# First batch norm's column sums moved from VectorE to TensorE through a shared helper, and the attention one-hots kept as fp32 and turned with a PE transpose

A Trainium2 kernel in raw Bass, reviewed for correctness before it was run.

## The reference

~~~python
import numpy as np
import jax
import jax.numpy as jnp
def _softmax(x, axis=-1):
    return jax.nn.softmax(x, axis=axis)
def _gelu(x):
    return jax.nn.gelu(x, approximate=True)
def _silu(x):
    return jax.nn.silu(x)
def _sigmoid(x):
    return jax.nn.sigmoid(x)
def _layernorm(x, axis=-1, eps=1e-05):
    m = jnp.mean(x, axis=axis, keepdims=True)
    v = jnp.var(x, axis=axis, keepdims=True)
    return (x - m) / jnp.sqrt(v + eps)
def _scatter_add(tgt, idx, src, axis=0):
    return tgt.at[idx].add(src)
def _segment_sum(src, seg, n):
    return jax.ops.segment_sum(src, seg, n)
kernel_name = 'mk_gnn_preln_d2_gnn_r8_095f28'
def setup_inputs(seed: int=0):
    np.random.seed(seed)
    _w = jnp.asarray
    def _rec_inputs():
        import jax
        import jax.numpy as jnp
        _gk = jax.random.key(seed)
        x = -0.0002117 + 1 * jax.random.normal(jax.random.fold_in(_gk, 1), (6250, 512), jnp.float32)
        src = jax.random.randint(jax.random.fold_in(_gk, 2), (100000,), 0, 6250, jnp.int32)
        dst = jax.random.randint(jax.random.fold_in(_gk, 3), (100000,), 0, 6250, jnp.int32)
        _o = jnp.argsort(dst, stable=True)
        src = src[_o]
        dst = dst[_o]
        return (x, src, dst)
    x, src, dst = _rec_inputs()
    def _L0_gnn_setup():
        import jax, jax.numpy as jnp
        import numpy as np
        N_NODES = 6250
        N_EDGES = 100000
        D_IN = 512
        D_OUT = 512
        EPS = 1e-05
        key = jax.random.key(seed)
        k1, k2, k3, k4, k5 = jax.random.split(key, 5)
        x = jax.random.normal(k1, (N_NODES, D_IN), dtype=jnp.float32)
        edge_index = jax.random.randint(k2, (2, N_EDGES), 0, N_NODES, dtype=jnp.int64)
        s = 1.0 / np.sqrt(D_IN)
        W_l = jax.random.uniform(k3, (D_OUT, D_IN), jnp.float32, -s, s)
        b_l = jnp.zeros((D_OUT,), jnp.float32)
        W_r = jax.random.uniform(k4, (D_OUT, D_IN), jnp.float32, -s, s)
        gamma = jnp.ones((D_OUT,), jnp.float32)
        beta = jnp.zeros((D_OUT,), jnp.float32)
        return {'x': x, 'edge_index': edge_index, 'W_l': W_l, 'b_l': b_l, 'W_r': W_r, 'gamma': gamma, 'beta': beta}
    _L0_gnn_all = _L0_gnn_setup()
    _L0_gnn_in = {k: v for k, v in _L0_gnn_all.items() if k in ('W_l', 'b_l', 'W_r', 'gamma', 'beta')}
    del _L0_gnn_all
    def _L1_gnn_setup():
        import jax, jax.numpy as jnp
        import numpy as np
        N_NODES = 5000
        N_EDGES = 80000
        DIM_H = 512
        N_HEADS = 8
        D_HEAD = DIM_H // N_HEADS
        def _exphormer_attn(x, edge_index, Wq, Wk, Wv):
            N, D = x.shape
            H, d = (N_HEADS, D_HEAD)
            Q = (x @ Wq).reshape(N, H, d)
            K = (x @ Wk).reshape(N, H, d)
            V = (x @ Wv).reshape(N, H, d)
            src, dst = (edge_index[0], edge_index[1])
            scale = np.float32(1.0 / np.sqrt(d))
            score = jnp.einsum('ehd,ehd->eh', K[src], Q[dst]) * scale
            score = jnp.exp(jnp.clip(score, -5.0, 5.0))[..., None]
            msg = V[src] * score
            wV = jax.ops.segment_sum(msg, dst, num_segments=N)
            Z = jax.ops.segment_sum(score, dst, num_segments=N)
            return (wV / (Z + 1e-06)).reshape(N, D)
        key = jax.random.key(seed)
        ks = jax.random.split(key, 8)
        x = jax.random.normal(ks[0], (N_NODES, DIM_H), dtype=jnp.float32)
        edge_index = jax.random.randint(ks[1], (2, N_EDGES), 0, N_NODES, dtype=jnp.int32)
        virt_h = jax.random.normal(ks[2], (1, DIM_H), dtype=jnp.float32)
        virt_edge_index = jnp.zeros((2, 1), dtype=jnp.int32)
        s = 1.0 / np.sqrt(DIM_H)
        Wq = jax.random.normal(ks[3], (DIM_H, DIM_H), dtype=jnp.float32) * s
        Wk = jax.random.normal(ks[4], (DIM_H, DIM_H), dtype=jnp.float32) * s
        Wv = jax.random.normal(ks[5], (DIM_H, DIM_H), dtype=jnp.float32) * s
        bn_gamma = jnp.ones((DIM_H,), dtype=jnp.float32)
        bn_beta = jnp.zeros((DIM_H,), dtype=jnp.float32)
        return {'x': x, 'edge_index': edge_index, 'virt_h': virt_h, 'virt_edge_index': virt_edge_index, 'Wq': Wq, 'Wk': Wk, 'Wv': Wv, 'bn_gamma': bn_gamma, 'bn_beta': bn_beta}
    _L1_gnn_all = _L1_gnn_setup()
    _L1_gnn_in = {k: v for k, v in _L1_gnn_all.items() if k in ('virt_h', 'virt_edge_index', 'Wq', 'Wk', 'Wv', 'bn_gamma', 'bn_beta')}
    del _L1_gnn_all
    return {'x': x, 'src': src, 'dst': dst, 'L0_gnn_W_l': _L0_gnn_in['W_l'], 'L0_gnn_b_l': _L0_gnn_in['b_l'], 'L0_gnn_W_r': _L0_gnn_in['W_r'], 'L0_gnn_gamma': _L0_gnn_in['gamma'], 'L0_gnn_beta': _L0_gnn_in['beta'], 'L1_gnn_virt_h': _L1_gnn_in['virt_h'], 'L1_gnn_virt_edge_index': _L1_gnn_in['virt_edge_index'], 'L1_gnn_Wq': _L1_gnn_in['Wq'], 'L1_gnn_Wk': _L1_gnn_in['Wk'], 'L1_gnn_Wv': _L1_gnn_in['Wv'], 'L1_gnn_bn_gamma': _L1_gnn_in['bn_gamma'], 'L1_gnn_bn_beta': _L1_gnn_in['bn_beta']}
def reference(x, src, dst, L0_gnn_W_l, L0_gnn_b_l, L0_gnn_W_r, L0_gnn_gamma, L0_gnn_beta, L1_gnn_virt_h, L1_gnn_virt_edge_index, L1_gnn_Wq, L1_gnn_Wk, L1_gnn_Wv, L1_gnn_bn_gamma, L1_gnn_bn_beta):
    import jax
    import jax.numpy as jnp
    def _L0_gnn_ref(x, edge_index, W_l, b_l, W_r, gamma, beta):
        import jax, jax.numpy as jnp
        import numpy as np
        N_NODES = 6250
        N_EDGES = 100000
        D_IN = 512
        D_OUT = 512
        EPS = 1e-05
        N = x.shape[0]
        src = edge_index[0]
        dst = edge_index[1]
        agg = jax.ops.segment_sum(x[src], dst, num_segments=N)
        deg = jax.ops.segment_sum(jnp.ones_like(dst, jnp.float32), dst, num_segments=N)
        mean_nb = agg / jnp.maximum(deg, 1.0)[:, None]
        h = mean_nb @ W_l.T + b_l + x @ W_r.T
        h = jax.nn.relu(h)
        mu = jnp.mean(h, axis=0)
        var = jnp.mean((h - mu) ** 2, axis=0)
        out = (h - mu) * jax.lax.rsqrt(var + EPS) * gamma + beta
        return out
    def _L1_gnn_ref(x, edge_index, virt_h, virt_edge_index, Wq, Wk, Wv, bn_gamma, bn_beta):
        import jax, jax.numpy as jnp
        import numpy as np
        N_NODES = 5000
        N_EDGES = 80000
        DIM_H = 512
        N_HEADS = 8
        D_HEAD = DIM_H // N_HEADS
        def _exphormer_attn(x, edge_index, Wq, Wk, Wv):
            N, D = x.shape
            H, d = (N_HEADS, D_HEAD)
            Q = (x @ Wq).reshape(N, H, d)
            K = (x @ Wk).reshape(N, H, d)
            V = (x @ Wv).reshape(N, H, d)
            src, dst = (edge_index[0], edge_index[1])
            scale = np.float32(1.0 / np.sqrt(d))
            score = jnp.einsum('ehd,ehd->eh', K[src], Q[dst]) * scale
            score = jnp.exp(jnp.clip(score, -5.0, 5.0))[..., None]
            msg = V[src] * score
            wV = jax.ops.segment_sum(msg, dst, num_segments=N)
            Z = jax.ops.segment_sum(score, dst, num_segments=N)
            return (wV / (Z + 1e-06)).reshape(N, D)
        h_attn = _exphormer_attn(x, edge_index, Wq, Wk, Wv)
        h = x + h_attn
        mean = jnp.mean(h, axis=0)
        var = jnp.mean(jnp.square(h - mean), axis=0)
        return (h - mean) * jax.lax.rsqrt(var + 1e-05) * bn_gamma + bn_beta
    edge_index = jnp.stack([src, dst])
    h = jnp.maximum(_layernorm(x, axis=-1), 0.0)
    x = x + _L0_gnn_ref(h, edge_index, L0_gnn_W_l, L0_gnn_b_l, L0_gnn_W_r, L0_gnn_gamma, L0_gnn_beta)
    h = jnp.maximum(_layernorm(x, axis=-1), 0.0)
    x = x + _L1_gnn_ref(h, edge_index, L1_gnn_virt_h, L1_gnn_virt_edge_index, L1_gnn_Wq, L1_gnn_Wk, L1_gnn_Wv, L1_gnn_bn_gamma, L1_gnn_bn_beta)
    return x
_drawn_inputs = setup_inputs
def setup_inputs(seed=0):
    import zlib
    import numpy as np
    out = dict(_drawn_inputs(seed))
    spreads = {'L0_gnn_b_l': (0.0, 0.1),
     'L0_gnn_gamma': (1.0, 0.2),
     'L0_gnn_beta': (0.0, 0.1),
     'L1_gnn_bn_gamma': (1.0, 0.2),
     'L1_gnn_bn_beta': (0.0, 0.1)}
    factors = {}
    for name, (base, spread) in spreads.items():
        noise = np.random.default_rng([zlib.crc32(name.encode()), seed]).standard_normal(out[name].shape)
        drawn = base * np.exp(spread * noise) if base else spread * noise
        out[name] = jnp.asarray(drawn.astype(out[name].dtype))
    for name, factor in factors.items():
        out[name] = (out[name] * factor).astype(out[name].dtype)
    return out
~~~

## The kernel before

This version passed the check below.

Parts that the change does not touch are left out, as marked.

~~~python
from contextlib import ExitStack
import concourse.bass as bass
from concourse import mybir
F32 = mybir.dt.float32
F32R = mybir.dt.float32r
I32 = mybir.dt.int32
I16 = mybir.dt.int16
ALU = mybir.AluOpType
ACT = mybir.ActivationFunctionType
AX = mybir.AxisListType.X
ds = bass.ds
P = 128
EPS = 1e-5
HEADS = 8
def build(nc, x, src, dst, W_l, b_l, W_r, gamma0, beta0, Wq, Wk, Wv, gamma1, beta1, out):
    N, D = x.shape
    E = src.shape[0]
    DH = D // HEADS
    KC = D // P
    WINDOWS = -(-N // P)
    LAST = N - (WINDOWS - 1) * P
    WIDTH = D + HEADS
    G = 2
    GE = G * P
    GROUPS = -(-E // GE)
    U = 8
    H = 2
    ITERS = -(-(GROUPS + WINDOWS - 1) // U)
    STEPS = ITERS * U
    TCH = -(-(STEPS + U) // P)
    TS = TCH * P
    TAIL = (GROUPS + 1) * GE - E
    OUTSIDE = 1 << 14
    PAIRS = WINDOWS // 2
    NB = 4
    FOURS = WINDOWS // NB
    QB = 4
    assert WINDOWS * WIDTH < 1 << 15 and N <= OUTSIDE and WINDOWS == 2 * PAIRS + 1 == NB * FOURS + 1 and TS <= 512 and GROUPS <= 512 and D == 512
    src_pad = nc.dram_tensor("src_pad", (GROUPS + 1, GE), I32).ap()
    dst_pad = nc.dram_tensor("dst_pad", (GROUPS + 1, GE), I32).ap()
    y_d = nc.dram_tensor("y_d", (WINDOWS * P, D), F32).ap()
    z_d = nc.dram_tensor("z_d", (WINDOWS * P, D), F32).ap()
    h1_d = nc.dram_tensor("h1_d", (WINDOWS * P, D), F32).ap()
    x1_d = nc.dram_tensor("x1_d", (WINDOWS * P, D), F32).ap()
    kv_d = nc.dram_tensor("kv_d", (WINDOWS * P, 2 * D), F32).ap()
    q_d = nc.dram_tensor("q_d", (WINDOWS * P, 2 * D), F32).ap()
    def sb(ctx, name, shape, dt=F32):
        return ctx.enter_context(nc.sbuf_tensor(name, shape, dt))
    def pb(ctx, name, shape):
        return ctx.enter_context(nc.psum_tensor(name, shape, F32))
    life = ExitStack()
    def sem(name):
        return life.enter_context(nc.semaphore(name))
    def sems(name, n):
        return [sem(f"{name}{k}") for k in range(n)]
    with life:
# ... lines 57 to 219 left out
        def dense(layer, given, A_bc=None, C_bc=None):
            M = len(given)
            tag = str(layer)
            with ExitStack() as ctx:
# ... lines 224 to 254 left out
                def _(block):
                    @block.sync
                    def _(sp):
# ... lines 258 to 261 left out
                        def keep(w, par):
                            sp.wait_ge(h_made, w + 1)
                            sp.dma_start(x1_d[ds(w * P, P), :], x1[:, par, :]).then_inc(kept[par], 16)
                            sp.dma_start(h1_d[ds(w * P, P), :], h[:, par, :]).then_inc(kept[par], 16)
                        def store(w, par):
                            sp.wait_ge(by_act, w + 1)
# ... lines 268 to 304 left out
                    if layer:
                        @block.gpsimd
                        def _(pool):
                            def shift(w, i, par):
                                pool.wait_ge(x_in[par], 16 * (i + 1))
                                nc.gpsimd.tensor_tensor(x_sb[:, par, :], x_sb[:, par, :], C_bc[:, :], ALU.add).then_inc(t_sum, 1)
                            with pool.Fori(0, PAIRS) as i:
                                for par in range(2):
# ... lines 313 to 315 left out
                    def _(dve):
# ... lines 317 to 328 left out
                        def statistics(w, i, par):
# ... lines 330 to 345 left out
                            then(nc.vector.bn_aggr(mv[:, :], st[:, :]), 4)
                            nc.vector.tensor_scalar(sd[:, :], mv[:, 1:2], EPS, None, ALU.add).then_inc(var_ready, 1)
                            dve.wait_ge(dev_ready, w + 1)
                            if later(w):
# ... lines 350 to 354 left out
                        def split_h(w, par):
                            if later(w):
                                dve.wait_ge(made, M * (w - 1))
                            part_low(w, ps_t[par][:, :], hT_lo[:, par, :], hT_hi[:, par, :], high, split)
                        def read(w, i, par):
                            dve.wait_ge(made, M * w + 2)
                            if later(w):
                                dve.wait_ge(stored[par], 32 * i)
                            if layer:
                                nc.vector.tensor_copy(o_sb[:, par, 0, :], ps_o[par][1][:, :])
                                dve.wait_ge(q_high, w + 1)
                                nc.vector.scalar_tensor_tensor(q_sb[:, par, 1, :], ps_o[par][0][:, :], DH ** -0.5,
                                                               q_sb[:, par, 0, :].bitcast(F32), ALU.mult, ALU.subtract).then_inc(by_dve, 1)
                            else:
                                nc.vector.tensor_tensor(o_sb[:, par, 1, :], ps_o[par][1][:, :], b_bc[:, :], ALU.add).then_inc(by_dve, 1)
                        statistics(0, 0, 0)
                        statistics(1, 0, 1)
# ... lines 372 to 388 left out
                    def _(act):
# ... lines 390 to 407 left out
                        def high_h(w, par):
                            act.wait_ge(turned, w + 1)
                            if later(w):
                                act.wait_ge(made, M * (w - 1))
                            nc.scalar.copy(hT_hi[:, par, :], ps_t[par][:, :]).then_inc(high, 1)
                        def read(w, i, par):
                            act.wait_ge(made, M * w + M if layer else M * w + 1)
                            if later(w):
                                act.wait_ge(stored[par], 32 * i)
# ... lines 417 to 440 left out
                    def _(pe):
                        if not layer:
                            for k in range(M):
                                pe.wait_ge(w_in, 16 * (k + 1))
                                for c in range(KC):
# ... lines 446 to 448 left out
                                    for o in range(KC):
                                        last = nc.tensor.transpose(ps_o[n % 2][0][:, o * P:(o + 1) * P],
                                                                   w_st[:, o, c * P:(c + 1) * P], ident[:, :])
                                    last.then_inc(w_turned, 1)
                            pe.wait_ge(b_in, 16)
                            nc.tensor.matmul(ps_o[0][1][:, :], ones[0:1, :], b_row[0:1, :], start=True, stop=True).then_inc(w_turned, 1)
                        def turn(w, par):
                            pe.wait_ge(h_made, w + 1)
                            if later(w):
                                pe.wait_ge(split, w - 1)
                            for c in range(KC):
                                last = nc.tensor.transpose(ps_t[par][:, c * P:(c + 1) * P], h[:, par, c * P:(c + 1) * P], ident[:, :])
                            last.then_inc(turned, 1)
                        def products(w, par):
                            pe.wait_ge(split, w + 1)
# ... lines 464 to 466 left out
                            for k in range(M):
                                for c in range(KC):
                                    hi, lo = (t[:, par, c * P:(c + 1) * P] for t in (hT_hi, hT_lo))
                                    for j, (a, b) in enumerate(((hi, w_hi), (hi, w_lo), (lo, w_hi))):
                                        last = nc.tensor.matmul(ps_o[par][k][:, :], a, b[:, k, c, :],
                                                                start=(c == 0 and j == 0), stop=(c == KC - 1 and j == 2))
                                last.then_inc(made, 1)
                        turn(0, 0)
                        pe.wait_ge(w_split, M * KC + (0 if layer else 1))
# ... lines 476 to 483 left out
        def aggregate():
            with ExitStack() as ctx:
# ... lines 486 to 495 left out
                def _(block):
                    @block.scalar
                    def _(act):
                        def stage(i, part):
                            nc.scalar.copy(idx[:, part, :], src_t[:, ds((i * U + part * H) * G, H * G)]).then_inc(staged, 1)
                        for part in range(U // H):
                            stage(0, part)
# ... lines 503 to 557 left out
                    def _(pe):
                        pe.sem_inc(ps_made, U)
                        with pe.Fori(0, ITERS) as i:
                            for u in range(U):
# ... lines 562 to 572 left out
                                for g in range(G):
                                    last = nc.tensor.matmul(psc[:, 0:2], hot[:, u, g, :], ones_r[:, :],
                                                            start=False, stop=(g == G - 1), skip_group_check=True)
                                last.then_inc(ps_made, 1)
        def load_values(engine, table, s, n, most):
            _, values = nc.values_load_multi_w_load_instructions(
                table[0:1, ds(s, n)], engines=[engine], min_val=0, max_val=most,
                skip_runtime_bounds_check_because="a step's window is one of 0..WINDOWS-1 by how the tables are made")
            return values
        def open_window(pe, pss, par, new):
            with pe.If(new):
                nc.tensor.matmul(pss[:, ds(par, D)], zero[0:1, 0:P], zero[0:1, :], start=True, stop=False, skip_group_check=True)
        def open_counts(pe, psc, new):
            with pe.If(new):
                nc.tensor.matmul(psc[:, 0:HEADS], zero[0:1, 0:P], zero[0:1, 0:HEADS], start=True, stop=False, skip_group_check=True)
        def flush_before(dve, pss, psc, width, s, new, ps_made, lead):
            with dve.If(new):
                [col] = load_values(mybir.EngineType.DVE, col_t, s - 1, 1, (WINDOWS - 1) * WIDTH)
                [par] = load_values(mybir.EngineType.DVE, par_t, s - 1, 1, D)
                dve.wait_ge(ps_made, s + lead)
                alone(dve)
                nc.vector.tensor_copy(sums[:, ds(col + D, width)], psc[:, 0:width])
                nc.vector.tensor_copy(sums[:, ds(col, D)], pss[:, ds(par, D)])
        def flush_last(pss, psc, width):
            par = (WINDOWS - 1) % 2 * D
            nc.vector.tensor_copy(window(WINDOWS - 1), pss[:, par:par + D])
            nc.vector.tensor_copy(sums[:, ds((WINDOWS - 1) * WIDTH + D, width)], psc[:, 0:width])
        def combine(S1, S2):
            with ExitStack() as ctx:
                z = sb(ctx, "z_sb", [P, NB, D])
                rd = sb(ctx, "rd", [P, WINDOWS])
                sq = sb(ctx, "sq", [P, NB, D])
                z_in, degrees, added_z, rect, squared, zero1, zero2, summed1, summed2 = (
                    sems("z_in", NB), sem("degrees"), sem("added_z"), sem("rect"), sem("squared"), sem("zero1"), sem("zero2"),
                    sem("summed1"), sem("summed2"))
                @nc_block()
                def _(block):
                    @block.sync
                    def _(sp):
                        def load(w, par):
                            sp.wait_ge(added_z, w + 1)
                            sp.dma_start(z[:, par, :], z_d[ds(w * P, P), :]).then_inc(z_in[par], 16)
                        with sp.Fori(0, FOURS) as i:
                            for par in range(NB):
                                load(NB * i + par, par)
                        load(WINDOWS - 1, 0)
                    @block.vector
                    def _(dve):
                        nc.vector.memset(S1[:, :], 0.0).then_inc(zero1, 1)
                        degree = sums[:, :].rearrange("p (w c) -> p w c", c=WIDTH)[:, :, D]
                        nc.vector.tensor_scalar(rd[:, :], degree, 1.0, None, ALU.max).then_inc(degrees, 1)
                        dve.wait_ge(degrees, 1)
                        nc.vector.reciprocal(rd[:, :], rd[:, :]).then_inc(degrees, 1)
                        dve.wait_ge(degrees, 2)
                        dve.wait_ge(zero1, 1)
                        spread = sums[:, :].rearrange("p (w c) -> p w c", c=WIDTH)[:, :, D + 1]
                        nc.vector.tensor_copy(spread, rd[:, :]).then_inc(degrees, 1)
                        dve.wait_ge(degrees, 3)
                        dve.sem_inc(added_z, NB)
                        def add_z(w, i, par):
                            dve.wait_ge(z_in[par], 16 * (i + 1))
                            alone(dve)
                            nc.vector.scalar_tensor_tensor(window(w), window(w), sums[:, ds(w * WIDTH + D + 1, 1)], z[:, par, :],
                                                           ALU.mult, ALU.add).then_inc(added_z, 1)
                        def add_h(w, n=P):
                            dve.wait_ge(rect, w + 1)
                            nc.vector.tensor_tensor(S1[0:n, :], S1[0:n, :], window(w)[0:n, :], ALU.add).then_inc(summed1, 1)
                            dve.wait_ge(summed1, w + 1)
                        for w in range(2):
                            add_z(w, 0, w)
                        with dve.Fori(0, FOURS - 1) as i:
                            for par in range(NB):
                                add_z(NB * i + par + 2, i + (par + 2) // NB, (par + 2) % NB)
                                add_h(NB * i + par)
                        for w in range(WINDOWS - 1 - NB, WINDOWS - 1):
                            if w + 2 < WINDOWS:
                                add_z(w + 2, (w + 2) // NB, (w + 2) % NB)
                            add_h(w)
                        add_h(WINDOWS - 1, LAST)
                    @block.scalar
                    def _(act):
                        def rectify(w):
                            act.wait_ge(added_z, w + NB + 1)
                            alone(act)
                            nc.scalar.activation(window(w), window(w), ACT.Relu).then_inc(rect, 1)
                        def square(w, i, par):
                            act.wait_ge(rect, w + 1)
                            if not isinstance(i, int) or i:
                                act.wait_ge(summed2, w - NB + 1)
                            alone(act)
                            nc.scalar.activation(sq[:, par, :], window(w), ACT.Square).then_inc(squared, 1)
                        rectify(0)
                        for w in range(NB):
# ... lines 666 to 673 left out
                    def _(pool):
                        nc.gpsimd.memset(S2[:, :], 0.0).then_inc(zero2, 1)
                        pool.wait_ge(zero2, 1)
                        def add_square(w, par, n=P):
                            pool.wait_ge(squared, w + 1)
                            nc.gpsimd.tensor_tensor(S2[0:n, :], S2[0:n, :], sq[0:n, par, :], ALU.add).then_inc(summed2, 1)
                            pool.wait_ge(summed2, w + 1)
                        with pool.Fori(0, FOURS) as i:
                            for par in range(NB):
                                add_square(NB * i + par, par)
                        add_square(WINDOWS - 1, 0, LAST)
        def batch_norm(tag, before, gamma, beta, after):
            with ExitStack() as ctx:
# ... lines 687 to 693 left out
                after(A_bc, C_bc)
        def coefficients(tag, gamma, beta, S1, S2, A_bc, C_bc):
            with ExitStack() as ctx:
                gb = sb(ctx, "gb" + tag, [1, 2, D])
# ... lines 698 to 702 left out
                def _(block):
# ... lines 704 to 708 left out
                    def _(pe):
                        nc.tensor.matmul(ps_s[0][:, :], ones[:, :], S1[:, :], start=True, stop=True).then_inc(tot, 1)
                        nc.tensor.matmul(ps_s[1][:, :], ones[:, :], S2[:, :], start=True, stop=True).then_inc(tot, 1)
                        pe.wait_ge(gb_in, 32)
                        for k in range(2):
                            nc.tensor.matmul(ps_s[2 + k][:, :], ones[0:1, :], gb[0:1, k, :], start=True, stop=True).then_inc(tot, 1)
                    @block.vector
                    def _(dve):
# ... lines 717 to 725 left out
                        then(nc.vector.scalar_tensor_tensor(var[:, :], ps_s[1][:, :], 1.0 / N, var[:, :], ALU.mult, ALU.subtract))
                        nc.vector.tensor_scalar(var[:, :], var[:, :], 0.0, EPS, ALU.max, ALU.add).then_inc(var_ready, 1)
                        dve.wait_ge(dev_ready, 1)
                        then(nc.vector.reciprocal(var[:, :], var[:, :]))
                        dve.wait_ge(tot, 4)
                        then(nc.vector.tensor_tensor(A_bc[:, :], ps_s[2][:, :], var[:, :], ALU.mult))
                        then(nc.vector.tensor_tensor(mu[:, :], mu[:, :], A_bc[:, :], ALU.mult))
                        then(nc.vector.tensor_tensor(C_bc[:, :], ps_s[3][:, :], mu[:, :], ALU.subtract))
                    @block.scalar
                    def _(act):
                        act.wait_ge(var_ready, 1)
                        nc.scalar.activation(var[:, :], var[:, :], ACT.Sqrt).then_inc(dev_ready, 1)
        def attend():
            def by_scalar(u):
                return 5
            with ExitStack() as ctx:
                kv = sb(ctx, "kv", [P, U, G, 2 * D])
                q = sb(ctx, "q", [P, QB * 2 * D], F32R)
                hot = sb(ctx, "hot1", [P, U, G, P], F32R)
                ident_r = sb(ctx, "ident_r", [P, P], F32R)
                hotT = sb(ctx, "hotT", [P, 2, G * P], F32R)
                score = sb(ctx, "score", [P, U, G * HEADS])
                wgt = sb(ctx, "wgt", [P, U, G * HEADS])
                idx = sb(ctx, "idx1", [P, U // H, H * G], I32)
                ps_q = [pb(ctx, f"ps_q{k}", [P, G * D]) for k in range(2)]
                rel = sb(ctx, "rel1", [P, U // H, H * G])
                ps_h = pb(ctx, "ps_h", [P, 512])
                pss = pb(ctx, "psa", [P, 2 * D])
                psc = pb(ctx, "psw", [P, 512])
                cleared_by, staged, rows_in, q_in = sems("cleared1_", 2), sem("staged1"), sems("rows_in1_", U), sems("q_in", QB)
                hot_made, hot_made_1, turned, copied, expanded, multiplied = (
                    sem("hot_made1"), sem("hot_made1_1"), sem("hot_turned"), sem("hot_copied"), sem("expanded"), sem("multiplied"))
# ... lines 758 to 766 left out
                def _(block):
                    def times(eng, at, first, last):
                        for t in range(first, 0):
                            at(-1, t + U)
# ... lines 771 to 780 left out
                    def _(sp):
                        def fetch(i, u, regs):
                            s, r = i * U + u, u % QB
                            row, col, new = regs
                            sp.wait_ge(expanded, s + 1)
                            sp.dma_start(q[:, ds(col[u], 2 * D)].bitcast(F32), q_d[ds(row[u], P), :], cond=new[u]).then_inc(q_in[r], 16)
                        with sp.Fori(0, ITERS) as i:
                            regs = [load_values(mybir.EngineType.SP, table, i * U, U, most) for table, most in
# ... lines 789 to 815 left out
                    def _(act):
# ... lines 817 to 821 left out
                        def copy_hot(s, i, u):
                            act.wait_ge(turned, s + 1)
                            act.wait_ge(expanded, s + 3)
                            nc.scalar.copy(hotT[:, u % 2, :], ps_h[:, 0:G * P]).then_inc(copied, 1)
                        def weigh(s, i, u):
                            act.wait_ge(clipped, s + 1)
                            nc.scalar.activation(wgt[:, u, :], score[:, u, :], ACT.Exp).then_inc(weighed, 1)
                            act.wait_ge(weighed, s + 1)
                            for g in range(G):
                                for h in range(by_scalar(u)):
                                    v = kv[:, u, g, D + h * DH:D + (h + 1) * DH]
                                    last = nc.scalar.mul(v, v, wgt[:, u, g * HEADS + h:g * HEADS + h + 1])
                            last.then_inc(by_act, 1)
                        def restage(i, part):
                            for u in range(part * H, part * H + H):
# ... lines 837 to 846 left out
                            if u == 0 and (not isinstance(i, int) or 0 < i < ITERS):
                                restage(i - 1, U // H - 1)
                            if step := steps(i, u, 2):
                                copy_hot(*step)
                        for part in range(U // H):
                            stage(0, part)
                        for u in range(1, U, 2):
                            nc.scalar.mul(kv[:, u, :, :].rearrange("p g (a b) -> p (g a) b", b=P),
                                          ones[:, :].unsqueeze(1).to_broadcast([P, G * 2 * D // P, P]), 0.0).then_inc(cleared_by[1], 1)
                        times(act, at, -2, 1)
                    @block.vector
                    def _(dve):
                        nc.vector.tensor_copy(ident_r[:, :], ident[:, :])
                        for u in range(0, U, 2):
                            nc.vector.memset(kv[:, u, :, :], 0.0).then_inc(cleared_by[0], 1)
                        dve.sem_inc(multiplied, 2)
                        def one_hot(s, i, u):
                            dve.wait_ge(ps_made, s + 1)
                            dve.wait_ge(staged, (s // H if isinstance(s, int) else i * (U // H) + u // H) + 1)
                            nc.vector.tensor_scalar(hot[:, u, 1, :], lane[:, :], rel[:, u // H, (u % H) * G + 1:(u % H) * G + 2],
                                                    None, ALU.is_equal).then_inc(hot_made_1, 1)
                        def multiply(s, i, u):
                            dve.wait_ge(rows_in[u], 16 * G * (i + 1))
                            dve.wait_ge(expanded, QB + s + 1)
                            k = kv[:, u, :, 0:D]
                            nc.vector.tensor_tensor(k, k, ps_q[u % 2][:, :].rearrange("p (g d) -> p g d", g=G), ALU.mult).then_inc(multiplied, 1)
                        def scale(s, i, u):
                            dve.wait_ge(weighed, s + 1)
                            HA = by_scalar(u)
                            v = kv[:, u, :, D + HA * DH:2 * D].rearrange("p g (h d) -> p g h d", d=DH)
                            w = wgt[:, u, :].rearrange("p (g h) -> p g h", g=G)[:, :, HA:HEADS]
                            nc.vector.tensor_tensor(v, v, w.unsqueeze(3).to_broadcast([P, G, HEADS - HA, DH]), ALU.mult).then_inc(by_dve, 1)
                        def reduce(s, i, u):
                            dve.wait_ge(multiplied, s + 3)
                            nc.vector.tensor_reduce(score[:, u, :].rearrange("p (g h) -> p g h", g=G),
                                                    kv[:, u, :, 0:D].rearrange("p g (h d) -> p g h d", h=HEADS),
                                                    AX, ALU.add).then_inc(reduced, 1)
                        def clip(s, i, u):
                            dve.wait_ge(reduced, s + 1)
# ... lines 886 to 905 left out
                        times(dve, at, -3, 1)
                        dve.wait_ge(ps_made, U + STEPS)
                        flush_last(pss, psc, HEADS)
                    @block.tensor
                    def _(pe):
                        pe.sem_inc(ps_made, U)
                        pe.sem_inc(expanded, QB)
                        def turn(s, i, u):
                            pe.wait_ge(hot_made, s + 1)
                            pe.wait_ge(hot_made_1, s + 1)
                            pe.wait_ge(copied, s + 1)
                            for g in range(G):
                                last = nc.tensor.matmul(ps_h[:, g * P:(g + 1) * P], hot[:, u, g, :], ident_r[:, :], start=True, stop=True)
                            last.then_inc(turned, 1)
                        def expand(s, i, u):
                            [col] = load_values(mybir.EngineType.PE, qcol_t, s, 1, (QB - 1) * 2 * D)
                            pe.wait_ge(copied, s + 2)
                            pe.wait_ge(q_in[u % QB], 16 * (i * (U // QB) + u // QB + 1))
                            pe.wait_ge(multiplied, s + 1)
                            for g in range(G):
                                for k in range(2):
                                    last = nc.tensor.matmul(ps_q[u % 2][:, g * D:(g + 1) * D], hotT[:, u % 2, g * P:(g + 1) * P],
                                                            q[:, ds(col + k * D, D)], start=(k == 0), stop=(k == 1))
                            last.then_inc(expanded, 1)
                        def total(s, i, u):
                            [par] = load_values(mybir.EngineType.PE, par_t, s, 1, D)
                            [new] = load_values(mybir.EngineType.PE, new_t, s, 1, 1)
                            pe.wait_ge(clipped, s + 1)
                            open_window(pe, pss, par, new)
                            pe.wait_ge(by_act, s + 1)
                            pe.wait_ge(by_dve, s + 1)
                            for g in range(G):
                                nc.tensor.matmul(pss[:, ds(par, D)], hot[:, u, g, :].bitcast(F32), kv[:, u, g, D:2 * D],
                                                 start=False, stop=(g == G - 1), skip_group_check=True)
                            pe.wait_ge(clipped, s + 2)
                            open_counts(pe, psc, new)
                            pe.wait_ge(weighed, s + 1)
                            for g in range(G):
                                last = nc.tensor.matmul(psc[:, 0:HEADS], hot[:, u, g, :].bitcast(F32), wgt[:, u, g * HEADS:(g + 1) * HEADS],
                                                        start=False, stop=(g == G - 1), skip_group_check=True)
                            last.then_inc(ps_made, 1)
                        def at(i, u):
                            if step := steps(i, u, -2):
                                total(*step)
                            if step := steps(i, u, 2):
                                turn(*step)
                            if step := steps(i, u, 1):
                                expand(*step)
                        times(pe, at, -2, 2)
        def attended(S1, S2):
            with ExitStack() as ctx:
# ... lines 957 to 963 left out
                def _(block):
                    @block.sync
                    def _(sp):
                        def load(w, b):
                            sp.wait_ge(made, w + 1)
                            sp.dma_start(h1[:, b, :], h1_d[ds(w * P, P), :]).then_inc(h_in[b], 16)
                        with sp.Fori(0, FOURS) as i:
                            for b in range(NB):
# ... lines 972 to 974 left out
                    def _(pool):
                        nc.gpsimd.memset(S2[:, :], 0.0).then_inc(zero2, 1)
                        pool.wait_ge(zero2, 1)
                        def add_square(w, b, n=P):
                            pool.wait_ge(squared, w + 1)
                            nc.gpsimd.tensor_tensor(S2[0:n, :], S2[0:n, :], sq[0:n, b, :], ALU.add).then_inc(summed2, 1)
                            pool.wait_ge(summed2, w + 1)
                        with pool.Fori(0, FOURS) as i:
                            for b in range(NB):
                                add_square(NB * i + b, b)
                        add_square(WINDOWS - 1, 0, LAST)
                    @block.tensor
                    def _(pe):
                        def total(w, n=P):
                            pe.wait_ge(made, w + NB + 1)
                            nc.tensor.matmul(ps_1[:, :], ones[0:n, :], window(w)[0:n, :], start=isinstance(w, int) and w == 0,
                                             stop=isinstance(w, int) and w == WINDOWS - 1).then_inc(summed1, 1)
                        for w in range(NB):
                            total(w)
                        with pe.Fori(1, FOURS) as i:
                            for b in range(NB):
                                total(NB * i + b)
                        total(WINDOWS - 1, LAST)
                    @block.scalar
                    def _(act):
                        def square(w, b):
                            act.wait_ge(made, w + NB + 1)
                            if not isinstance(w, int) or w >= NB:
                                act.wait_ge(summed2, w - NB + 1)
                            alone(act)
                            nc.scalar.activation(sq[:, b, :], window(w), ACT.Square).then_inc(squared, 1)
                        for w in range(NB):
                            square(w, w)
                        with act.Fori(1, FOURS) as i:
                            for b in range(NB):
# ... lines 1010 to 1012 left out
                    def _(dve):
                        dve.sem_inc(made, NB)
                        weights = sums[:, :].rearrange("p (w c) -> p w c", c=WIDTH)[:, :, D:WIDTH]
                        nc.vector.tensor_scalar(weights, weights, 1e-6, None, ALU.add).then_inc(inverse, 1)
                        dve.wait_ge(inverse, 1)
                        nc.vector.reciprocal(weights, weights).then_inc(inverse, 1)
                        dve.wait_ge(inverse, 2)
                        def weight(w):
                            v = window(w).rearrange("p (h d) -> p h d", h=HEADS)
                            z = sums[:, ds(w * WIDTH + D, HEADS)].unsqueeze(2).to_broadcast([P, HEADS, DH])
                            nc.vector.tensor_tensor(v, v, z, ALU.mult).then_inc(weighted, 1)
                        def add_h1(w, i, b):
                            dve.wait_ge(h_in[b], 16 * (i + 1))
                            dve.wait_ge(weighted, w + 1)
                            nc.vector.tensor_tensor(window(w), window(w), h1[:, b, :], ALU.add).then_inc(made, 1)
                        weight(0)
                        with dve.Fori(0, FOURS) as i:
                            for b in range(NB):
                                weight(NB * i + b + 1)
                                add_h1(NB * i + b, i, b)
                        add_h1(WINDOWS - 1, FOURS, 0)
                        dve.wait_ge(summed1, WINDOWS)
                        nc.vector.tensor_scalar(S1[:, :], ps_1[:, :], 1.0 / P, None, ALU.mult)
        def finish(A_bc, C_bc):
            with ExitStack() as ctx:
                x1 = sb(ctx, "x1b", [P, NB, D])
                o = sb(ctx, "o", [P, NB, D])
                x_in, shifted, scaled, done, stored = sems("x_in3", NB), sem("shifted"), sem("scaled1"), sem("done"), sems("stored_", NB)
                @nc_block()
                def _(block):
                    @block.sync
                    def _(sp):
                        def load(w, b):
                            sp.wait_ge(done, w + 1)
                            sp.dma_start(x1[:, b, :], x1_d[ds(w * P, P), :]).then_inc(x_in[b], 16)
                        with sp.Fori(0, FOURS) as i:
                            for b in range(NB):
# ... lines 1050 to 1052 left out
                    def _(act):
                        def store(w, b, n=P):
                            act.wait_ge(done, w + NB + 1)
                            act.dma_start(out[ds(w * P, n), :], o[0:n, b, :]).then_inc(stored[b], 16)
                        with act.Fori(0, FOURS) as i:
                            for b in range(NB):
                                store(NB * i + b, b)
                        store(WINDOWS - 1, 0, LAST)
                        for b in range(NB):
                            act.wait_ge(stored[b], 16 * (FOURS + (b == 0)))
                    @block.gpsimd
                    def _(pool):
                        def shift(w, i, b):
                            pool.wait_ge(x_in[b], 16 * (i + 1))
                            nc.gpsimd.tensor_tensor(x1[:, b, :], x1[:, b, :], C_bc[:, :], ALU.add).then_inc(shifted, 1)
                        with pool.Fori(0, FOURS) as i:
                            for b in range(NB):
# ... lines 1070 to 1072 left out
                    def _(dve):
                        dve.sem_inc(done, NB)
                        def scale(w):
                            nc.vector.tensor_tensor(window(w), window(w), A_bc[:, :], ALU.mult).then_inc(scaled, 1)
                        def add(w, i, b):
                            dve.wait_ge(shifted, w + 1)
                            dve.wait_ge(scaled, w + 1)
                            if not isinstance(i, int) or i:
                                dve.wait_ge(stored[b], 16 * i)
                            nc.vector.tensor_tensor(o[:, b, :], window(w), x1[:, b, :], ALU.add).then_inc(done, 1)
                        scale(0)
                        for w in range(NB):
# ... lines 1085 to 1097 left out
def kernel(**inputs):
# ... lines 1099 to 1105 left out
    for name in names:
        a = np.ascontiguousarray(inputs[name])
        arrays["in_" + name] = a
        args.append(nc.dram_tensor("in_" + name, a.shape, mybir.dt.from_np(a.dtype), kind="ExternalInput").ap())
    shape = inputs["x"].shape
    result = nc.dram_tensor("result", shape, F32, kind="ExternalOutput").ap()
# ... lines 1112 to 1115 left out
~~~

## The change

The column sums that `combine` built on VectorE, one add per window, become ones-matmuls accumulating in one PSUM bank. This is the method `attended` already uses, so both now share `column_sums` and `share_of`. VectorE is left with the `add_z` stream only, without waiting on ScalarE's Relu for each window. In `attend` the one-hot matrices are held as plain fp32, so they can be turned by a PE transpose against `ident`, and the `ident_r` copy and the bitcasts go away.

~~~diff
--- before.py
+++ after.py
@@ -596,15 +596,29 @@
         def flush_last(pss, psc, width):
             par = (WINDOWS - 1) % 2 * D
             nc.vector.tensor_copy(window(WINDOWS - 1), pss[:, par:par + D])
             nc.vector.tensor_copy(sums[:, ds((WINDOWS - 1) * WIDTH + D, width)], psc[:, 0:width])
+        def column_sums(pe, ps, ready, lead, summed):
+            def total(w, n=P):
+                pe.wait_ge(ready, w + lead + 1)
+                nc.tensor.matmul(ps[:, :], ones[0:n, :], window(w)[0:n, :], start=isinstance(w, int) and w == 0,
+                                 stop=isinstance(w, int) and w == WINDOWS - 1).then_inc(summed, 1)
+            for w in range(NB):
+                total(w)
+            with pe.Fori(1, FOURS) as i:
+                for b in range(NB):
+                    total(NB * i + b)
+            total(WINDOWS - 1, LAST)
+        def share_of(S1, ps):
+            nc.vector.tensor_scalar(S1[:, :], ps[:, :], 1.0 / P, None, ALU.mult)
         def combine(S1, S2):
             with ExitStack() as ctx:
                 z = sb(ctx, "z_sb", [P, NB, D])
                 rd = sb(ctx, "rd", [P, WINDOWS])
                 sq = sb(ctx, "sq", [P, NB, D])
-                z_in, degrees, added_z, rect, squared, zero1, zero2, summed1, summed2 = (
-                    sems("z_in", NB), sem("degrees"), sem("added_z"), sem("rect"), sem("squared"), sem("zero1"), sem("zero2"),
+                ps_1 = pb(ctx, "ps_1a", [P, 512])
+                z_in, degrees, added_z, rect, squared, zero2, summed1, summed2 = (
+                    sems("z_in", NB), sem("degrees"), sem("added_z"), sem("rect"), sem("squared"), sem("zero2"),
                     sem("summed1"), sem("summed2"))
                 @nc_block()
                 def _(block):
                     @block.sync
@@ -617,15 +631,13 @@
                                 load(NB * i + par, par)
                         load(WINDOWS - 1, 0)
                     @block.vector
                     def _(dve):
-                        nc.vector.memset(S1[:, :], 0.0).then_inc(zero1, 1)
                         degree = sums[:, :].rearrange("p (w c) -> p w c", c=WIDTH)[:, :, D]
                         nc.vector.tensor_scalar(rd[:, :], degree, 1.0, None, ALU.max).then_inc(degrees, 1)
                         dve.wait_ge(degrees, 1)
                         nc.vector.reciprocal(rd[:, :], rd[:, :]).then_inc(degrees, 1)
                         dve.wait_ge(degrees, 2)
-                        dve.wait_ge(zero1, 1)
                         spread = sums[:, :].rearrange("p (w c) -> p w c", c=WIDTH)[:, :, D + 1]
                         nc.vector.tensor_copy(spread, rd[:, :]).then_inc(degrees, 1)
                         dve.wait_ge(degrees, 3)
                         dve.sem_inc(added_z, NB)
@@ -633,23 +645,17 @@
                             dve.wait_ge(z_in[par], 16 * (i + 1))
                             alone(dve)
                             nc.vector.scalar_tensor_tensor(window(w), window(w), sums[:, ds(w * WIDTH + D + 1, 1)], z[:, par, :],
                                                            ALU.mult, ALU.add).then_inc(added_z, 1)
-                        def add_h(w, n=P):
-                            dve.wait_ge(rect, w + 1)
-                            nc.vector.tensor_tensor(S1[0:n, :], S1[0:n, :], window(w)[0:n, :], ALU.add).then_inc(summed1, 1)
-                            dve.wait_ge(summed1, w + 1)
-                        for w in range(2):
-                            add_z(w, 0, w)
-                        with dve.Fori(0, FOURS - 1) as i:
+                        with dve.Fori(0, FOURS) as i:
                             for par in range(NB):
-                                add_z(NB * i + par + 2, i + (par + 2) // NB, (par + 2) % NB)
-                                add_h(NB * i + par)
-                        for w in range(WINDOWS - 1 - NB, WINDOWS - 1):
-                            if w + 2 < WINDOWS:
-                                add_z(w + 2, (w + 2) // NB, (w + 2) % NB)
-                            add_h(w)
-                        add_h(WINDOWS - 1, LAST)
+                                add_z(NB * i + par, i, par)
+                        add_z(WINDOWS - 1, FOURS, 0)
+                        dve.wait_ge(summed1, WINDOWS)
+                        share_of(S1, ps_1)
+                    @block.tensor
+                    def _(pe):
+                        column_sums(pe, ps_1, rect, 0, summed1)
                     @block.scalar
                     def _(act):
                         def rectify(w):
                             act.wait_ge(added_z, w + NB + 1)
@@ -740,10 +746,9 @@
                 return 5
             with ExitStack() as ctx:
                 kv = sb(ctx, "kv", [P, U, G, 2 * D])
                 q = sb(ctx, "q", [P, QB * 2 * D], F32R)
-                hot = sb(ctx, "hot1", [P, U, G, P], F32R)
-                ident_r = sb(ctx, "ident_r", [P, P], F32R)
+                hot = sb(ctx, "hot1", [P, U, G, P])
                 hotT = sb(ctx, "hotT", [P, 2, G * P], F32R)
                 score = sb(ctx, "score", [P, U, G * HEADS])
                 wgt = sb(ctx, "wgt", [P, U, G * HEADS])
                 idx = sb(ctx, "idx1", [P, U // H, H * G], I32)
@@ -855,9 +860,8 @@
                                           ones[:, :].unsqueeze(1).to_broadcast([P, G * 2 * D // P, P]), 0.0).then_inc(cleared_by[1], 1)
                         times(act, at, -2, 1)
                     @block.vector
                     def _(dve):
-                        nc.vector.tensor_copy(ident_r[:, :], ident[:, :])
                         for u in range(0, U, 2):
                             nc.vector.memset(kv[:, u, :, :], 0.0).then_inc(cleared_by[0], 1)
                         dve.sem_inc(multiplied, 2)
                         def one_hot(s, i, u):
@@ -914,9 +918,9 @@
                             pe.wait_ge(hot_made, s + 1)
                             pe.wait_ge(hot_made_1, s + 1)
                             pe.wait_ge(copied, s + 1)
                             for g in range(G):
-                                last = nc.tensor.matmul(ps_h[:, g * P:(g + 1) * P], hot[:, u, g, :], ident_r[:, :], start=True, stop=True)
+                                last = nc.tensor.transpose(ps_h[:, g * P:(g + 1) * P], hot[:, u, g, :], ident[:, :])
                             last.then_inc(turned, 1)
                         def expand(s, i, u):
                             [col] = load_values(mybir.EngineType.PE, qcol_t, s, 1, (QB - 1) * 2 * D)
                             pe.wait_ge(copied, s + 2)
@@ -934,15 +938,15 @@
                             open_window(pe, pss, par, new)
                             pe.wait_ge(by_act, s + 1)
                             pe.wait_ge(by_dve, s + 1)
                             for g in range(G):
-                                nc.tensor.matmul(pss[:, ds(par, D)], hot[:, u, g, :].bitcast(F32), kv[:, u, g, D:2 * D],
+                                nc.tensor.matmul(pss[:, ds(par, D)], hot[:, u, g, :], kv[:, u, g, D:2 * D],
                                                  start=False, stop=(g == G - 1), skip_group_check=True)
                             pe.wait_ge(clipped, s + 2)
                             open_counts(pe, psc, new)
                             pe.wait_ge(weighed, s + 1)
                             for g in range(G):
-                                last = nc.tensor.matmul(psc[:, 0:HEADS], hot[:, u, g, :].bitcast(F32), wgt[:, u, g * HEADS:(g + 1) * HEADS],
+                                last = nc.tensor.matmul(psc[:, 0:HEADS], hot[:, u, g, :], wgt[:, u, g * HEADS:(g + 1) * HEADS],
                                                         start=False, stop=(g == G - 1), skip_group_check=True)
                             last.then_inc(ps_made, 1)
                         def at(i, u):
                             if step := steps(i, u, -2):
@@ -984,18 +988,9 @@
                                 add_square(NB * i + b, b)
                         add_square(WINDOWS - 1, 0, LAST)
                     @block.tensor
                     def _(pe):
-                        def total(w, n=P):
-                            pe.wait_ge(made, w + NB + 1)
-                            nc.tensor.matmul(ps_1[:, :], ones[0:n, :], window(w)[0:n, :], start=isinstance(w, int) and w == 0,
-                                             stop=isinstance(w, int) and w == WINDOWS - 1).then_inc(summed1, 1)
-                        for w in range(NB):
-                            total(w)
-                        with pe.Fori(1, FOURS) as i:
-                            for b in range(NB):
-                                total(NB * i + b)
-                        total(WINDOWS - 1, LAST)
+                        column_sums(pe, ps_1, made, NB, summed1)
                     @block.scalar
                     def _(act):
                         def square(w, b):
                             act.wait_ge(made, w + NB + 1)
@@ -1031,9 +1026,9 @@
                                 weight(NB * i + b + 1)
                                 add_h1(NB * i + b, i, b)
                         add_h1(WINDOWS - 1, FOURS, 0)
                         dve.wait_ge(summed1, WINDOWS)
-                        nc.vector.tensor_scalar(S1[:, :], ps_1[:, :], 1.0 / P, None, ALU.mult)
+                        share_of(S1, ps_1)
         def finish(A_bc, C_bc):
             with ExitStack() as ctx:
                 x1 = sb(ctx, "x1b", [P, NB, D])
                 o = sb(ctx, "o", [P, NB, D])
~~~

## The check

The check is the build for the chip, then a run in the instruction-level simulator with its race detector on. The run must end, and the outputs must be finite and agree with the reference within bounds. The ways it can end:

A. it passes
B. a data race: two accesses to the same memory (SBUF, PSUM or DRAM) that nothing orders, a PSUM bank conflict among them
C. a semaphore race: a wait that different increments can meet, or an increment or clear that is not ordered with a wait and can change what the wait sees
D. deadlock or hang: instructions wait on each other for ever, whether the build finds the cycle, the simulator stops, or the run times out
E. NaN or inf turns up in an output or on the way
F. wrong values: finite, but they differ from the reference by more than the check allows
G. a read of memory that was never written or still holds another tile's data, or an access out of bounds
H. the build refuses the kernel: no space, an operand or instruction that the hardware rules do not allow, or a check of the builder such as low-precision accumulation
I. the chip stops the program with an error

## The review, before the run

Sizes: N = 6250, WINDOWS = 49, LAST = 106, NB = 4, FOURS = 12, D = 512, WIDTH = 520.

**`summed1` in `combine`.** TensorE issues 4 totals, then `pe.Fori(1, FOURS)` gives 11 × 4 = 44, then one more: 49. `dve.wait_ge(summed1, WINDOWS)` asks for 49. Only TensorE increments it now, since `add_h` is gone.

**`rect` to TensorE.** `column_sums(pe, ps_1, rect, 0, summed1)` waits for `w + 1`, the count that `square` and the old `add_h` used. `rect` starts at 0, so lead 0 is right. `made` in `attended` and `added_z` start at NB, and `attended` passes NB. After Relu nothing in the block writes `window(w)`: ScalarE's Square and TensorE both only read it.

**`add_z` and the `z` buffers.** The new loop covers w = 0..47 with `add_z(NB * i + par, i, par)`, then `add_z(WINDOWS - 1, FOURS, 0)`. The last waits for `z_in[0]` ≥ 208, which is 13 loads into buffer 0 (w = 0, 4, …, 48). A load of w + 4 needs `added_z` ≥ w + 5, which is 4 plus the completed adds 0..w. Each `z_in` semaphore therefore has one DMA in flight.

**VectorE running ahead of ScalarE.** `add_h` used to keep VectorE about two windows ahead. Each window is its own slice of `sums`, and the scalar at `w * WIDTH + D + 1` lies outside the 512 data columns. No buffer depended on that limit. The `degrees` waits still order the `spread` column, and `zero1` went away together with its memset. `alone(dve)` is kept; its body is not shown, but the call still precedes the same instruction.

**Deadlock.** ScalarE waits on `added_z`, `rect` and `summed2`; SP waits on `added_z`; GpSimd waits on `squared`. The visible lines show none of them waiting on `summed1`. The chain is SP → VectorE → ScalarE → TensorE → VectorE's final read, with no cycle.

**PSUM in `combine`.** `ps_1a` is [128, 512] fp32, exactly one bank. The phases shown open PSUM tensors in their own `ExitStack`. The matmul at w = 0 has `start=True` and later ones accumulate, so per the Trainium skill's page "PSUM — Partial Sum Buffer" stale bits in the bank are cleared. VectorE reads the bank only after all 49 increments, so there is no collision.

**Value of `S1`.** The ones-matmul leaves the column total on every partition, and `share_of` divides by 128. `coefficients` sums `S1` over 128 partitions and gets the total back. `ps` is 512 columns and D == 512, so `S1` is fully written without its memset. The last window contracts only `[0:106]`, so padding rows stay out as before. Its readiness for the next block rests on the block boundary, as in `attended`.

**The turn in `attend`.** The old matmul gave hot.T @ I; `nc.tensor.transpose(..., hot[:, u, g, :], ident[:, :])` gives the same matrix. Input, identity and PSUM output are all fp32, the form `dense` uses on `h` and `w_st`. Two 128-column outputs fit the one-bank `ps_h`; `dense` puts four in a bank. Values are 0 or 1, so rounding into `hotT` (float32r) is exact.

**Other users of `hot`.** The two `total` matmuls drop `.bitcast(F32)` and pair fp32 with fp32 `kv` and `wgt`, as the bitcast did. `expand` still pairs float32r `hotT` with float32r `q`. The VectorE writer emits fp32; the g = 0 writer is not shown, but an fp32 destination is no stricter. Reuse is still gated by `ps_made`, raised by a later TensorE instruction than the transpose.

**Order in `attend`.** The waits on `hot_made`, `hot_made_1` and `copied`, and the `turned` increment on the last transpose, are unchanged. Removing the `ident_r` copy removes no increment. `ident` was written in an earlier phase.

**Capacity.** SBUF use falls by 512 B per partition in `attend`; its PSUM stays at 4 + 1 + 2 + 1 = 8 banks.

Least trust: the hidden lines of `attend`, where a leftover use of `ident_r` or of a float32r `hot` would stop the build. After that, whether the new bank fits beside anything hidden that stays live.

Chances: A 90%, B 3%, C 1%, D 1%, E 0.5%, F 1.5%, G 0.5%, H 2%, I 0.5%.

Forecast: A

## The result

The version passed the check.

## Which parts matter

Each of these was run through the same check:

- the change without its part at lines 637 to 745 (from `def add_h(w, n=P):`) of the kernel before: was refused by the build ("AssertionError: matmul: lhsT has dtype dt.float32r and rhs dt.float32; when either input is float32 or float32r both must have the same dtype (the compiler back end fails NEFF generation with NCC_IBIR034 "Mixing of 32-bit and non-32-bit Matmult inputs not supported"); tensor_copy one operand into a tile of the other's dtype /   line 965, in _: times(pe, at, -2, 2) /   line 782, in times: at(-1, t + U)")
- the change without its part at lines 988 to 1035 (from `def total(w, n=P):`) of the kernel before: passed the check

## Why

The version passed, so the edits are sound together in the simulator. The combine edit was not run by itself, so what follows about it rests on the printed code and the pass.

**Counting `summed1`.** `column_sums` issues 4 totals, then `pe.Fori(1, FOURS)` issues 11 × 4 = 44, then one more for the last window: 49. VectorE waits for `dve.wait_ge(summed1, WINDOWS)`, which is 49. One total fewer would leave VectorE waiting for ever (not run).

**The lead.** `column_sums(pe, ps_1, rect, 0, summed1)` waits for `rect` to reach w + 1, because `rect` starts from zero. In `attended` the helper gets `NB`, because `dve.sem_inc(made, NB)` has put 4 into `made` beforehand. With `NB` on `rect` the last total would wait for 53, although there are only 49 windows to rectify. With 0 on `made` a total could run up to four windows before its data was final. Neither slip was run.

**The `z` buffers.** Window w + 4 is loaded after `sp.wait_ge(added_z, w + 1)` has been evaluated at w + 4. That value is the 4 from `dve.sem_inc(added_z, NB)` plus the adds of windows 0 to w. The rewritten VectorE loop keeps one `add_z` per window, and the final `add_z(WINDOWS - 1, FOURS, 0)` waits for 16 × 13 = 208 on `z_in[0]`, which 13 loads into buffer 0 supply. VectorE may now run further ahead of ScalarE, but each window has its own columns of `sums`.

**The value of `S1`.** The ones operand leaves the column total on every output partition. `share_of` divides by 128 and `coefficients` adds the 128 rows again, which restores the total. Without that factor the sum would be 128 times too large. `share_of` writes all of `S1`, so the removed memset is not needed. The last total contracts only `[0:n, :]` with n = 106, so padding rows add nothing.

**PSUM.** Only w = 0 has `start=True`; later totals add into the one 2 KiB bank. VectorE reads it after the last increment.

**The one-hot dtype.** Three things move together: the declaration `hot = sb(ctx, "hot1", [P, U, G, P])`, the transpose against fp32 `ident`, and the products without `.bitcast(F32)`. The run without lines 637 to 745, which put back the float32r `hot`, shows that the declaration cannot stay float32r once the other two have changed; no other split was run. The build refused it with "lhsT has dtype dt.float32r and rhs dt.float32". The printed trace goes no deeper than `times: at(-1, t + U)`, so it does not name whether the turn or a product was the call refused. That run also put back `add_h`, but the build stopped before any simulation, so it says nothing about how `combine` runs.

The two transposes into `ps_h` share a bank. The Trainium skill's "PSUM — Partial Sum Buffer" says that transposes packed into one bank are harmless because nothing accumulates.

**`attended`.** The run without lines 988 to 1035 also passed. There the helper only replaces the same code, and it is not needed for correctness.

The evidence does not settle whether the change is faster.

## On a chip

No run on a chip is shown. The simulator pass leaves open the low-order bits of a 49-step fp32 accumulation in PSUM, now in place of VectorE adds, and any speed gained; nothing shown measures either. The bank handling has support from the PSUM skill page: the first total has `start=True`, so bits left by earlier kernels do not enter the sum.

## The review in hindsight

The forecast was right. What decided it for `combine` was counting 4 + 44 + 1 totals against `WINDOWS`, and checking the lead passed to the helper against the starting value of each semaphore: "`rect` starts at 0, so lead 0 is right."

For `attend`, the review followed each printed user of `hot` and found every fp32 product among them paired with an fp32 operand. It also warned that a leftover "float32r `hot` would stop the build". The run that put the float32r declaration back was refused for exactly such a mixed pair.

One step rested on inference. For the hidden g = 0 writer of `hot` it argued that "an fp32 destination is no stricter", without a line to show it. The pass bears this out, and the review did list those hidden lines as the place of least trust.

## What to carry to other kernels

When a loop is lifted into a helper that two callers share, check each caller's semaphore for its starting value: a lead that suits one that was pre-incremented makes the other wait for a count that never comes. When a tile's dtype changes, list every matmul that reads it, because fp32 and float32r operands may not be mixed and the build refuses the first pair it meets. When a sum moves from a running add to a ones-matmul, follow its scale through to the consumer, and check that the new write covers whatever a removed memset used to fill.
